# A change to a kernel

A Trainium2 kernel in Tile. Each change is traced through the code before it is run; then its result is given, and at the end why.

## The reference

~~~python
import numpy as np
import jax
import jax.numpy as jnp
def _softmax(x, axis=-1):
    return jax.nn.softmax(x, axis=axis)
def _gelu(x):
    return jax.nn.gelu(x, approximate=True)
def _silu(x):
    return jax.nn.silu(x)
def _sigmoid(x):
    return jax.nn.sigmoid(x)
def _layernorm(x, axis=-1, eps=1e-05):
    m = jnp.mean(x, axis=axis, keepdims=True)
    v = jnp.var(x, axis=axis, keepdims=True)
    return (x - m) / jnp.sqrt(v + eps)
def _scatter_add(tgt, idx, src, axis=0):
    return tgt.at[idx].add(src)
def _segment_sum(src, seg, n):
    return jax.ops.segment_sum(src, seg, n)
kernel_name = 'mk_gnn_preln_d1_gnn_r8_06bf6d'
def setup_inputs(seed: int=0):
    np.random.seed(seed)
    _w = jnp.asarray
    def _rec_inputs():
        import jax
        import jax.numpy as jnp
        _gk = jax.random.key(seed)
        x = -0.0003713 + 1 * jax.random.normal(jax.random.fold_in(_gk, 1), (12500, 256), jnp.float32)
        _s = jax.random.randint(jax.random.fold_in(_gk, 2), (100000,), 0, 12500, jnp.int32)
        _d = jax.random.randint(jax.random.fold_in(_gk, 3), (100000,), 0, 12500, jnp.int32)
        _loop = jnp.arange(12500, dtype=jnp.int32)
        src = jnp.concatenate([_s, _d, _loop])
        dst = jnp.concatenate([_d, _s, _loop])
        _o = jnp.argsort(dst, stable=True)
        src = src[_o]
        dst = dst[_o]
        edge_type_8 = jax.random.randint(jax.random.fold_in(_gk, 12), (212500,), 0, 8, jnp.int32)
        return (x, src, dst, edge_type_8)
    x, src, dst, edge_type_8 = _rec_inputs()
    def _L0_gnn_setup():
        import jax, jax.numpy as jnp
        import numpy as np
        N_NODES = 6250
        N_EDGES = 100000
        IN_FEAT = 256
        OUT_FEAT = 256
        NUM_RELS = 8
        ALPHA = 0.5
        key = jax.random.key(seed)
        k1, k2, k3, k4, k5, k6 = jax.random.split(key, 6)
        x = jax.random.normal(k1, (N_NODES, IN_FEAT), dtype=jnp.float32)
        edge_index = jax.random.randint(k2, (2, N_EDGES), 0, N_NODES, dtype=jnp.int64)
        edge_type = jax.random.randint(k3, (N_EDGES,), 0, NUM_RELS, dtype=jnp.int64)
        gain = float(np.sqrt(2.0))
        lim_w = gain * float(np.sqrt(6.0 / (IN_FEAT + OUT_FEAT)))
        weight = jax.random.uniform(k4, (NUM_RELS, IN_FEAT, OUT_FEAT), dtype=jnp.float32, minval=-lim_w, maxval=lim_w)
        loop_weight = jax.random.uniform(k5, (IN_FEAT, OUT_FEAT), dtype=jnp.float32, minval=-lim_w, maxval=lim_w)
        h_bias = jnp.zeros((OUT_FEAT,), dtype=jnp.float32)
        return {'edge_index': edge_index, 'x': x, 'edge_type': edge_type, 'weight': weight, 'h_bias': h_bias, 'loop_weight': loop_weight}
    _L0_gnn_all = _L0_gnn_setup()
    _L0_gnn_in = {k: v for k, v in _L0_gnn_all.items() if k in ('weight', 'h_bias', 'loop_weight')}
    del _L0_gnn_all
    return {'x': x, 'src': src, 'dst': dst, 'edge_type_8': edge_type_8, 'L0_gnn_weight': _L0_gnn_in['weight'], 'L0_gnn_h_bias': _L0_gnn_in['h_bias'], 'L0_gnn_loop_weight': _L0_gnn_in['loop_weight']}
def reference(x, src, dst, edge_type_8, L0_gnn_weight, L0_gnn_h_bias, L0_gnn_loop_weight):
    import jax
    import jax.numpy as jnp
    def _L0_gnn_ref(edge_index, x, edge_type, weight, h_bias, loop_weight):
        import jax, jax.numpy as jnp
        import numpy as np
        N_NODES = 6250
        N_EDGES = 100000
        IN_FEAT = 256
        OUT_FEAT = 256
        NUM_RELS = 8
        ALPHA = 0.5
        num_nodes = x.shape[0]
        src, dst = (edge_index[0], edge_index[1])
        hx = jnp.einsum('ni,rio->rno', x, weight)
        msg = hx[edge_type, src]
        agg = jax.ops.segment_sum(msg, dst, num_segments=num_nodes)
        node_repr = agg * jnp.asarray(ALPHA, x.dtype) ** 0.5
        node_repr = node_repr + h_bias
        loop_message = x @ loop_weight
        node_repr = node_repr + loop_message * jnp.asarray(1.0 - ALPHA, x.dtype) ** 0.5
        return node_repr
    edge_index = jnp.stack([src, dst])
    h = jnp.maximum(_layernorm(x, axis=-1), 0.0)
    x = x + _L0_gnn_ref(edge_index, h, edge_type_8, L0_gnn_weight, L0_gnn_h_bias, L0_gnn_loop_weight)
    return x
_drawn_inputs = setup_inputs
def setup_inputs(seed=0):
    import zlib
    import numpy as np
    out = dict(_drawn_inputs(seed))
    spreads = {'L0_gnn_h_bias': (0.0, 0.31)}
    factors = {}
    for name, (base, spread) in spreads.items():
        noise = np.random.default_rng([zlib.crc32(name.encode()), seed]).standard_normal(out[name].shape)
        drawn = base * np.exp(spread * noise) if base else spread * noise
        out[name] = jnp.asarray(drawn.astype(out[name].dtype))
    for name, factor in factors.items():
        out[name] = (out[name] * factor).astype(out[name].dtype)
    return out
~~~

## The kernel

This version passes the check below. Parts that the changes do not touch are left out, as marked.

~~~python
import dataclasses
from contextlib import ExitStack
import concourse.bass as bass
import concourse.tile as tile
from concourse import mybir
from concourse.masks import make_identity, make_lower_triangular
from concourse._compat import with_exitstack
F32 = mybir.dt.float32
BF16 = mybir.dt.bfloat16
I32 = mybir.dt.int32
AF = mybir.ActivationFunctionType
ALU = mybir.AluOpType
AX = mybir.AxisListType
PSUM = bass.MemoryType.PSUM
DRAM = bass.MemoryType.DRAM
SYNC_DEP = mybir.DependencyInfo(mybir.DependencyClass.Sync, mybir.DependencyReason.DATA)
DVE = mybir.EngineType.DVE
P = 128
SP = mybir.EngineType.SP
EPS = 1e-5
ALPHA = 0.5
XG = 4
EDGES = 267
LASTS = 22
WIN = 22
REACH = ((0, 22), (4, 18))
GROUP = 128
SLOTS = 6
CLEARED = 3
RING = GROUP * SLOTS
MSGS = 60
AHEAD = 58
QUAD = 4
LEAD = 8
PAIR = 2
LAG = 1
DELAY = 6
REST = 3
BATCH = 4
ROWS = 6
FIRST = 4
SINGLE = 64
FETCH = 3
SOURCES = 16
LATE = 8
PREP = 184
STEP = 2
OPS = 3
REGS = 16
class Plan:
    def __init__(self, N, E):
        U = PAIR * P
        first = P * U
        self.NU = NU = -(-E // U) if E <= first else P + -(-(E - first) // EDGES)
        self.EU = E - (NU - 1) * U if E <= first else E - first - (NU - P - 1) * EDGES
        self.NT = NU * PAIR - (1 if self.EU <= P else 0)
        self.rate = N / E * EDGES
        s = 6.5 * (E / 4) ** 0.5 + EDGES
        lines = [(U, 0), (EDGES, first - P * EDGES)]
        last = (1.1 * EDGES, 1.1 * (first - P * EDGES) - 0.1 * E - 1.5 * EDGES + s)
        self.low = [(a * N / E, (b - s) * N / E) for a, b in [*lines, last]]
        self.high = [(a * N / E, (b + s) * N / E) for a, b in lines]
        self.starts = list(range(0, N, GROUP))
        self.ends = self.starts[1:] + [N]
        self.NG = len(self.starts)
        self.last = [
            min([NU - 1, *(int((e + 2 - b) / a) + 1 for a, b in self.low)]) for e in self.ends]
        self.last[-1] = NU - 1
        self.first = [
            max(0, min(int((s - WIN - 2 - b) / a) for a, b in self.high) - 1) if s else 0
            for s in self.starts]
        self.blocks = [
            [k for k in range(1, -(-NU // P))
             if max(a * P * k + b for a, b in self.low) <= e + 2
             and max(a * min(NU - 1, P * k + P - 1) + b for a, b in self.high) + WIN + LASTS + 2 >= s]
            for s, e in zip(self.starts[::XG], self.starts[XG::XG] + [N])]
        self.typed = min([q for q, b in enumerate(self.blocks) if b], default=len(self.blocks))
        assert XG * self.typed >= SLOTS
def general_path(tc, x, src, dst, etype, bias, out, h32, w, wl, ident):
    nc = tc.nc
    N, D = x.shape
    E = src.shape[0]
    KC = D // P
    R = w.shape[2] // D
    with tc.tile_pool(name="gd", bufs=1, space=DRAM) as gd, \
            tc.tile_pool(name="gc", bufs=1) as gc, \
            tc.tile_pool(name="gs", bufs=1) as gs, \
            tc.tile_pool(name="gp", bufs=1, space=PSUM) as gp:
        hx = gd.tile([N * R, D], F32, name="hx")
        acc = gd.tile([N + P, D], F32, name="gacc")
        before = gc.tile([P, P], F32, name="before")
        make_lower_triangular(nc, before, val=1.0, diag=False)
        spare = gc.tile([P, 1], F32, name="spare")
        nc.gpsimd.iota(spare, pattern=[[0, 1]], base=N, channel_multiplier=1,
                       allow_small_or_imprecise_dtypes=True)
        bias_bc = gc.tile([P, D], F32, name="bias_bc")
        nc.sync.dma_start(
            bias_bc, bass.AP(tensor=bias.tensor, offset=bias.offset, ap=[[0, P], [1, D]]))
        def at(a, start, n):
            return a[start : start + n] if isinstance(start, int) else a[bass.ds(start, n)]
        def nodes(d0, n):
            hr = gs.tile([P, D], F32, name="g_hr")
            nc.sync.dma_start(hr[:n], at(h32, d0, n))
            xr = gs.tile([P, D], F32, name="g_xr")
            nc.sync.dma_start(xr[:n], at(x, d0, n))
            pt = gp.tile([P, KC, P], F32, name="g_pt")
            for c in range(KC):
                nc.tensor.transpose(pt[:, c, :n], hr[:n, c * P : (c + 1) * P], ident[:n, :n])
            ht = gs.tile([P, KC, P], F32, name="g_ht")
            nc.vector.tensor_copy(ht[:, :, :n], pt[:, :, :n])
            ph = gp.tile([P, D], F32, name="g_ph")
# ... lines 112 to 116 left out
            hs = gs.tile([P, R, D], F32, name="g_hs")
            for r in range(R):
                pr = gp.tile([P, D], F32, name="g_pr")
# ... lines 120 to 126 left out
        def edges(e0, n):
            column = [[1, n], [1, 1]]
            c = {}
            for name, a in (("s", src), ("d", dst), ("t", etype)):
                i = gs.tile([P, 1], I32, name=f"g_{name}")
                nc.sync.dma_start(i[:n], at(a, e0, n).rearrange("(p q) -> p q", q=1))
                c[name] = gs.tile([P, 1], F32, name=f"g_{name}f")
                nc.vector.tensor_copy(c[name][:n], i[:n])
            row = gs.tile([P, P], I32, name="g_row")
            nc.sync.dma_start(row[:n, :n], at(dst, e0, n).unsqueeze(0).to_broadcast([n, n]))
            same = gs.tile([P, P], F32, name="g_same")
            nc.vector.tensor_copy(same[:n, :n], row[:n, :n])
            nc.vector.tensor_scalar(same[:n, :n], same[:n, :n], c["d"][:n], None, op0=ALU.is_equal)
            earlier = gs.tile([P, P], F32, name="g_earlier")
            nc.vector.tensor_mul(earlier[:n, :n], same[:n, :n], before[:n, :n])
            moved = gs.tile([P, 1], F32, name="g_moved")
            nc.vector.tensor_reduce(moved[:n], earlier[:n, :n], AX.X, ALU.max)
            away = gs.tile([P, 1], F32, name="g_away")
            nc.vector.tensor_sub(away[:n], spare[:n], c["d"][:n])
            nc.vector.tensor_mul(away[:n], away[:n], moved[:n])
            to = gs.tile([P, 1], I32, name="g_to")
            nc.vector.tensor_add(to[:n], away[:n], c["d"][:n])
            of = gs.tile([P, 1], I32, name="g_of")
            nc.vector.scalar_tensor_tensor(
                of[:n], c["s"][:n], float(R), c["t"][:n], op0=ALU.mult, op1=ALU.add)
            m = gs.tile([P, D], F32, name="g_m")
# ... lines 153 to 155 left out
            ps = gp.tile([P, D], F32, name="g_ps")
            nc.tensor.matmul(ps[:n], same[:n, :n], m[:n], start=True, stop=True)
            ss = gs.tile([P, D], F32, name="g_ss")
# ... lines 159 to 181 left out
):
    nc = tc.nc
    N, D = x.shape
    E = src.shape[0]
    R = weight.shape[0]
    KC = D // P
    C = R * max(n for _, n in REACH)
    assert KC * R * WIN <= 512
    plan = Plan(N, E)
    NT = plan.NT
    U = PAIR * P
    NU = plan.NU
    EU = plan.EU
    NB = -(-NU // P)
    TB, SB = (R - 1).bit_length(), (LASTS - 1).bit_length()
# ... lines 197 to 199 left out
    dram = ctx.enter_context(tc.tile_pool(name="dram", bufs=1, space=DRAM))
    h32 = dram.tile([N, D], F32, name="h32")
    const = ctx.enter_context(tc.tile_pool(name="const", bufs=1))
    ident = const.tile([P, P], F32, name="ident")
    eps = const.tile([P, 1], F32, name="eps")
    ones = const.tile([P, 1], F32, name="ones")
    bias_in = const.tile([P, D], F32, name="bias_in")
    w = const.tile([P, KC, R * D], F32, name="w")
    wl = const.tile([P, KC, D], F32, name="wl")
    low = const.tile([P, NB], F32, name="low")
    high = const.tile([P, NB], F32, name="high")
    counts = const.tile([P, NB], F32, name="counts")
    line = const.tile([P, XG * GROUP], F32, name="line")
    node = const.tile([P, XG], F32, name="node")
    ones_b = const.tile([P, P], BF16, name="ones_b")
    zero = const.tile([P, 1], F32, name="zero")
    flag = const.tile([1, 1], I32, name="flag")
    NK = -(-N // RING)
    wraps = const.tile([P, NK], F32, name="wraps")
    def place_of(t):
        u, i = divmod(t, PAIR)
        return u // P, i, u % P
    with ExitStack() as main:
        ring = main.enter_context(tc.tile_pool(name="ringp", bufs=1))
        acc = ring.tile([P, KC, R, RING + 2 * WIN], F32, name="acc")
        ep = main.enter_context(tc.tile_pool(name="ep", bufs=1))
        rowp = main.enter_context(tc.tile_pool(name="rowp", bufs=ROWS))
        idx = main.enter_context(tc.tile_pool(name="idx", bufs=2))
        cols = main.enter_context(tc.tile_pool(name="cols", bufs=3))
        small = main.enter_context(tc.tile_pool(name="small", bufs=4))
        msgs = main.enter_context(tc.tile_pool(name="msgs", bufs=MSGS // PAIR))
        ohs = main.enter_context(tc.tile_pool(name="ohs", bufs=2 + LEAD // QUAD))
        early = main.enter_context(tc.tile_pool(name="early", bufs=1))
        marks = main.enter_context(tc.tile_pool(name="marks", bufs=1))
        selves = main.enter_context(tc.tile_pool(name="selves", bufs=SLOTS + 1))
        types = main.enter_context(tc.tile_pool(name="types", bufs=2))
        ps_e = main.enter_context(tc.tile_pool(name="ps_e", bufs=4, space=PSUM))
        ps_c = main.enter_context(tc.tile_pool(name="ps_c", bufs=1, space=PSUM))
        fixed = ps_c.tile([P, 512], F32, name="fixed")
# ... lines 239 to 241 left out
        ps_d = main.enter_context(tc.tile_pool(name="ps_d", bufs=1, space=PSUM))
        ps_o = main.enter_context(tc.tile_pool(name="ps_o", bufs=1, space=PSUM))
        outs = [ps_o.tile([P, 2, D], F32, name=f"po{i}") for i in range(2)]
# ... lines 245 to 249 left out
        def load_indices(b):
# ... lines 251 to 256 left out
            for name, a, more in (("s", src, 0), ("d", dst, 1 if b else 0), ("t", etype, 0)):
                n = ep.tile([P, EDGES + 1], I32, name=f"nat_{name}")
# ... lines 259 to 272 left out
        def turned(got, cols, to):
            def turn():
                pt = ps_d.tile([P, 512], F32, tag="pt", name="ptr")
                for i in range(PAIR):
                    half = slice(i * P, (i + 1) * P)
                    nc.tensor.transpose(pt[:, half], got[cols][:, half], ident)
                nc.vector.tensor_copy(to(), pt[:, :U])
            return [turn]
        def work_tile(got, name, tag, dtype=F32, n=EDGES):
            got[name] = ep.tile([P, n], dtype, tag=f"work{tag}", name=name)
            return got[name]
        def compacted(got, bit, bits):
            def step(k):
                m = work_tile(got, "moves", 5, I32)
                nc.vector.tensor_single_scalar(m, packed, 1 << (bit + k), op=ALU.bitwise_and)
                nc.vector.copy_predicated(
                    packed[:, : EDGES - (1 << k)], m[:, 1 << k :], packed[:, 1 << k :])
            return [lambda k=k: step(k) for k in range(bits)]
        def kept_sources(b, got):
            def keep():
                single[b] = idx.tile([P, P], I32, name="single")
                nc.vector.tensor_copy(single[b], got["sf"][:, P:U])
            return [] if b == 0 else [keep]
        def sources(b, got):
            if b == 0:
                def copy():
                    nc.vector.tensor_copy(work_tile(got, "sf", 2)[:, :U], got["s"][:, :U])
                return [copy, *turned(
                    got, "sf", lambda: gidx.setdefault(b, idx.tile([P, U], I32, name="gidx")))]
            def rises():
                nc.vector.tensor_tensor(
                    work_tile(got, "rise", 0), got["d"][:, 1:], got["d"][:, :EDGES], op=ALU.subtract)
            def stays():
                nc.vector.tensor_scalar(
                    work_tile(got, "stay", 1), got["rise"], 0.0, None, op0=ALU.is_equal)
                firsts[b] = small.tile([P, 1], F32, name="firsts")
                nc.vector.tensor_copy(firsts[b], got["d"][:, 0:1])
            def shifts():
                nc.vector.scalar_tensor_tensor(
                    work_tile(got, "code", 2), got["d"][:, :EDGES], firsts[b], got["stay"],
                    op0=ALU.subtract, op1=ALU.mult)
            def codes():
                nc.vector.scalar_tensor_tensor(
                    got["code"], got["code"], float(R), got["t"][:, :EDGES], op0=ALU.mult, op1=ALU.add)
            def packs():
                nc.vector.scalar_tensor_tensor(
                    packed, got["s"][:, :EDGES], float(1 << (TB + SB)), got["code"],
                    op0=ALU.mult, op1=ALU.add)
            def unpacks():
                nc.vector.tensor_single_scalar(
                    work_tile(got, "from", 5, I32)[:, :U], packed[:, :U], TB + SB,
                    op=ALU.logical_shift_right)
                nc.vector.tensor_scalar(
                    work_tile(got, "sf", 2)[:, :U], got["from"][:, :U], 0.0, float(N - 1),
                    op0=ALU.max, op1=ALU.min)
                nc.vector.tensor_single_scalar(
                    work_tile(got, "rest", 3, I32)[:, :U], packed[:, :U], (1 << (TB + SB)) - 1,
                    op=ALU.bitwise_and)
            return [rises, stays, shifts, codes, packs, *compacted(got, TB, SB), unpacks,
                    *turned(got, "sf", lambda: gidx.setdefault(b, idx.tile([P, U], I32, name="gidx"))),
                    *kept_sources(b, got)]
        def last_edges(b, got):
            if b == 0:
                return []
            def selves_():
                nc.vector.tensor_tensor(
                    work_tile(got, "same", 5), got["s"][:, :EDGES], got["d"][:, :EDGES], op=ALU.is_equal)
            def ends():
                nc.vector.scalar_tensor_tensor(
                    work_tile(got, "end", 4), got["rise"], 1.0, got["same"],
                    op0=ALU.is_equal, op1=ALU.mult)
            def moves():
                nc.vector.scalar_tensor_tensor(
                    got["rise"], got["d"][:, :EDGES], firsts[b], line[:, :EDGES],
                    op0=ALU.subtract, op1=ALU.subtract)
            def codes():
                nc.vector.scalar_tensor_tensor(
                    got["rise"], got["rise"], -2.0 * R, got["t"][:, :EDGES], op0=ALU.mult, op1=ALU.add)
            def packs():
                nc.vector.scalar_tensor_tensor(
                    packed, got["rise"], 1.0, got["end"],
                    op0=ALU.add, op1=ALU.mult)
            def number():
                got["ends"] = small.tile([P, 1], F32, name="number")
                nc.vector.tensor_reduce(got["ends"], got["end"], AX.X, ALU.add)
                stops[b] = small.tile([P, 1], F32, name="ends")
                nc.vector.tensor_tensor(stops[b], firsts[b], got["ends"], op=ALU.add)
            def kept():
                nc.vector.tensor_single_scalar(
                    work_tile(got, "kinds", 5, I32)[:, :LASTS], packed[:, :LASTS], 2 * R - 1,
                    op=ALU.bitwise_and)
                loops[b] = small.tile([P, 2, LASTS + 2], BF16, name="loops")
                nc.vector.scalar_tensor_tensor(
                    loops[b][:, 0, :LASTS], line[:, :LASTS], got["ends"], got["kinds"][:, :LASTS],
                    op0=ALU.is_lt, op1=ALU.mult)
            def begins():
                first = small.tile([P, 2], I32, name="parts")
                for i, m in enumerate((~255 & (1 << 24) - 1, 255)):
                    nc.vector.tensor_single_scalar(
                        first[:, i : i + 1], got["d"][:, 0:1], m, op=ALU.bitwise_and)
                nc.vector.tensor_copy(loops[b][:, 0, LASTS:], first)
                nc.vector.tensor_scalar(
                    loops[b][:, 1, :], loops[b][:, 0, :], -1.0, None, op0=ALU.mult)
            return [selves_, ends, moves, codes, packs, number,
                    *compacted(got, TB + 1, (EDGES - 1).bit_length()), kept, begins]
        def columns(b, got):
            halves = [(slice(i * P, (i + 1) * P), o, n) for i, (o, n) in enumerate(REACH)]
            def bases():
                if b == 0:
                    firsts[b] = got["d"][:, 0:1]
                got["base"] = small.tile([P, 1], F32, name="base")
                nc.vector.tensor_scalar(
                    got["base"], firsts[b], low[:, b : b + 1], high[:, b : b + 1],
                    op0=ALU.max, op1=ALU.min)
            def plain():
                nc.vector.tensor_scalar(
                    work_tile(got, "col", 2)[:, :U], got["d"][:, :U], got["base"], None,
                    op0=ALU.subtract)
            def plain_from():
                work_tile(got, "there", 1)
                for h, o, _ in halves:
                    nc.vector.tensor_scalar(
                        got["there"][:, h], got["col"][:, h], float(o), None, op0=ALU.is_ge)
            def plain_to():
                nc.vector.scalar_tensor_tensor(
                    got["there"][:, :U], got["col"][:, :U], float(WIN), got["there"][:, :U],
                    op0=ALU.is_lt, op1=ALU.mult)
            def plain_typed():
                nc.vector.scalar_tensor_tensor(
                    got["col"][:, :U], got["col"][:, :U], float(R), got["t"][:, :U],
                    op0=ALU.mult, op1=ALU.add)
            def plain_final():
                for h, o, _ in halves:
                    nc.vector.scalar_tensor_tensor(
                        got["col"][:, h], got["col"][:, h], float(1 - R * o), got["there"][:, h],
                        op0=ALU.add, op1=ALU.mult)
            def plain_sum():
                nc.vector.tensor_reduce(
                    counts[:, b : b + 1], got["there"][:, :U], AX.X, ALU.add)
            def offs():
                got["off"] = small.tile([P, 1], F32, name="off")
                nc.vector.tensor_tensor(got["off"], firsts[b], got["base"], op=ALU.subtract)
                got["add"] = small.tile([P, PAIR], F32, name="add")
                for i, (_, o, _) in enumerate(halves):
                    nc.vector.tensor_scalar(
                        got["add"][:, i : i + 1], got["off"], float(R), float(1 - R * o),
                        op0=ALU.mult, op1=ALU.add)
            def fits():
                got["fit"] = small.tile([P, 1], F32, name="fit")
                nc.vector.tensor_scalar(got["fit"], got["off"], 0.0, None, op0=ALU.is_ge)
                nc.vector.scalar_tensor_tensor(
                    got["fit"], got["off"], float(WIN), got["fit"], op0=ALU.is_le, op1=ALU.mult)
            def number():
                got["stays"] = small.tile([P, 1], F32, name="stays")
                nc.vector.tensor_reduce(got["stays"], got["stay"], AX.X, ALU.add)
            def there():
                nc.vector.tensor_scalar(
                    work_tile(got, "there", 1)[:, :U], line[:, :U], got["stays"], None, op0=ALU.is_lt)
            def moved():
                work_tile(got, "col", 2)
                for i, (h, _, _) in enumerate(halves):
                    nc.vector.tensor_scalar(
                        got["col"][:, h], got["rest"][:, h], got["add"][:, i : i + 1], 0.0,
                        op0=ALU.add, op1=ALU.max)
            def to():
                for h, _, n in halves:
                    nc.vector.scalar_tensor_tensor(
                        got["there"][:, h], got["col"][:, h], float(n * R), got["there"][:, h],
                        op0=ALU.is_le, op1=ALU.mult)
            def final():
                nc.vector.tensor_tensor(
                    got["col"][:, :U], got["col"][:, :U], got["there"][:, :U], op=ALU.mult)
            def valid():
                nc.vector.tensor_scalar(
                    got["there"][:, :U], got["col"][:, :U], 0.0, None, op0=ALU.is_gt)
            def sum_():
                got["valid"] = small.tile([P, 1], F32, name="valid")
                nc.vector.tensor_reduce(got["valid"], got["there"][:, :U], AX.X, ALU.add)
            def all_():
                nc.vector.scalar_tensor_tensor(
                    got["valid"], got["ends"], float(LASTS), got["valid"], op0=ALU.min, op1=ALU.add)
                nc.vector.tensor_tensor(
                    counts[:, b : b + 1], got["valid"], got["fit"], op=ALU.mult)
            if b == 0:
                return [
                    bases, plain, plain_from, plain_to, plain_typed, plain_final, plain_sum, *turned(
                        got, "col", lambda: col.setdefault(b, cols.tile([P, U], F32, name="cols")))]
            return [bases, offs, fits, number, there, moved, to, final, valid, sum_, all_,
                    *turned(got, "col", lambda: col.setdefault(b, cols.tile([P, U], F32, name="cols")))]
        def places(b, got):
            def wraps_():
                got["wrapped"] = small.tile([P, NK], F32, name="wrapped")
                nc.vector.tensor_scalar(
                    got["wrapped"], wraps, got["base"][:, 0:1], None, op0=ALU.is_lt)
            def turns():
                got["turns"] = small.tile([P, 1], F32, name="turns")
                nc.vector.tensor_reduce(got["turns"], got["wrapped"], AX.X, ALU.add)
            def position():
                got["pos"] = small.tile([P, 1], F32, name="pos")
                nc.vector.scalar_tensor_tensor(
                    got["pos"], got["turns"], float(-RING), got["base"][:, 0:1],
                    op0=ALU.mult, op1=ALU.add)
            def turn():
                pt = ps_d.tile([P, 512], F32, tag="pt", name="ptr")
                nc.tensor.transpose(pt[0:1, :P], got["pos"], ident)
                place[b] = small.tile([1, P], I32, name="offs")
                nc.vector.tensor_copy(place[b], pt[0:1, :P])
            return [wraps_, turns, position, turn]
        def verdict(got):
            def count():
                got["count"] = small.tile([P, 1], F32, name="count")
                nc.vector.tensor_reduce(got["count"], counts, AX.X, ALU.add)
            def compare():
                pt = ps_d.tile([P, 512], F32, tag="pt", name="ptr")
                nc.tensor.matmul(pt[0:1, 0:1], got["count"], ones, start=True, stop=True)
                nc.vector.tensor_scalar(flag, pt[0:1, 0:1], float(E), None, op0=ALU.not_equal)
            def load():
                state["general"] = nc.values_load(flag[0:1, 0:1], min_val=0, max_val=1)
            return [count, compare, load]
        place = {}
        def prepare(b):
            got = {}
            return [
                lambda: got.update(load_indices(b)), *sources(b, got), *last_edges(b, got),
                *columns(b, got), *places(b, got), *(verdict(got) if b == NB - 1 else [])]
        pieces = []
        for d in range(0, N, XG * P):
# ... lines 500 to 503 left out
        def rows_of(a, i):
            d, k, n = pieces[i]
            return a[d : d + k * n].rearrange("(k p) d -> p k d", p=n)
        def moments(rows_, n, k, name):
            stats = small.tile([P, BATCH, 6], F32, name=f"{name}stats")
            mv = small.tile([P, BATCH, 2], F32, name=f"{name}mv")
# ... lines 510 to 513 left out
            rstd = small.tile([P, BATCH], F32, name=f"{name}rstd")
            nc.scalar.activation(rstd[:n, :k], mv[:n, :k, 1], AF.Sqrt, bias=eps[:n], scale=1.0)
            shift = small.tile([P, BATCH], F32, name=f"{name}shift")
            def after():
                nc.vector.reciprocal(rstd[:n, :k], rstd[:n, :k])
                nc.vector.scalar_tensor_tensor(
                    shift[:n, :k], mv[:n, :k, 0], -1.0, rstd[:n, :k], op0=ALU.mult, op1=ALU.mult)
                for j in range(k):
                    nc.scalar.activation(
                        rows_[j], rows_[j], AF.Relu, bias=shift[:n, j : j + 1], scale=rstd[:n, j : j + 1])
            return after
        xts = {}
        def load_rows(i):
            if i < len(pieces):
                _, k, n = pieces[i]
                xts[i] = rowp.tile([P, XG, D], F32, tag="rows", name="xt")
                nc.sync.dma_start(xts[i][:n, :k, :], rows_of(x, i))
        def norm_rows(i):
            d, k, n = pieces[i]
            xt = xts.pop(i)
            after = moments([xt[:n, j, :] for j in range(k)], n, k, "n_")
            def rest():
                after()
                nc.sync.dma_start(rows_of(h32, i), xt[:n, :k, :])
                load_rows(i + ROWS - 2)
            return rest
        def gather(t):
            if t % PAIR == 0:
                both = msgs.tile([P, PAIR, D], F32, name="msg")
# ... lines 543 to 558 left out
        def load_sources(t, r0):
            b, _, u = place_of(t)
            _, vals = nc.values_load_multi_w_load_instructions(
                single[b][u : u + 1, r0 : r0 + SOURCES], engines=[SP], min_val=0, max_val=N - 1,
                skip_runtime_bounds_check_because="clamped to the table where they are computed")
            for i, v in reversed(list(enumerate(vals))):
                fetches.insert(0, lambda i=i, v=v: nc.sync.dma_start(
                    msg[t][r0 + i : r0 + i + 1, :], h32[bass.ds(v, 1), :]))
        def fetch(n):
            for _ in range(min(n, len(fetches))):
                fetches.pop(0)()
        def onehots(t):
            n = min(QUAD, NT - t)
            o = ohs.tile([P, QUAD // PAIR, PAIR, C], F32, tag="oh", name="oh")
# ... lines 573 to 584 left out
        def load_offsets(u0):
            n = min(REGS, NU - u0)
            b, q = divmod(u0, P)
            _, vals = nc.values_load_multi_w_load_instructions(
                place[b][0:1, q : q + n], engines=[DVE], min_val=0, max_val=RING - 1,
                skip_runtime_bounds_check_because="clamped to the ring where it is computed")
            for i, v in enumerate(vals):
                offsets[u0 + i] = v
        def edge_sums(t):
            m, o = msg.pop(t), oh.pop(t)
            if t % PAIR == 0:
                bank = ps_e.tile([P, 512], F32, name="ps")
# ... lines 597 to 608 left out
        def add_sums(u, ps):
            a = acc[:, :, :, bass.ds(offsets.pop(u), WIN)]
            a = dataclasses.replace(a, dep_tracking_offset=order)
            ps = ps.rearrange("p c (d r) -> p c r d", r=R)
            i = nc.vector.tensor_tensor(a, a, ps, op=ALU.add)
            added[u] = i.ins
            for g in range(1, plan.NG):
                if plan.first[g] == u:
                    assert not plan.first[g] or (g, "slot") in zeroed
                    for k in [k for k in zeroed if k[0] == g or k[1] == "wrap"]:
                        tc.add_manual_dep(
                            i.ins, zeroed.pop(k).name, SYNC_DEP, reason="columns are empty")
        def clear(g):
            s0 = g % SLOTS * GROUP
            a = acc[:, :, :, s0 : s0 + GROUP].rearrange("p c r d -> p (c r) d")
            i = nc.scalar.activation(a, zero.unsqueeze(2).to_broadcast([P, KC * R, GROUP]), AF.Copy)
            zeroed[g, "slot"] = i.ins
        def turn_nodes(g, pool):
            n = plan.ends[g] - plan.starts[g]
            rows_ = got["h", g // XG][:, g % XG, :]
            pst = ps_d.tile([P, 512], F32, tag="pt", name="pst")
            pst = pst[:, : KC * P].rearrange("p (c d) -> p c d", c=KC)
            for c in range(KC):
                nc.tensor.transpose(
                    pst[:, c, :n], rows_[:n, c * P : (c + 1) * P], ident[:n, :n])
            got["self", g] = pool.tile([P, KC, GROUP], F32, name="self_t")
            copy = nc.scalar.activation(got["self", g][:, :, :n], pst[:, :, :n], AF.Copy)
            return pst, copy.ins
        def begin(g):
# ... lines 638 to 642 left out
            for r in range(R):
# ... lines 644 to 646 left out
                if r == 0:
                    tc.add_manual_dep(i.ins, copy.name, SYNC_DEP, reason="one reader at a time")
            zeroed[g, "slot"] = i.ins
        def mark(q):
            while any(b not in loops for b in plan.blocks[q]):
                background.pop(0)[1]()
            marked[q] = []
            for k, b in enumerate(plan.blocks[q]):
                m = marks.tile([P, 2, XG * GROUP], BF16, tag=f"mark{k}", name="mark")
                for i, edge in enumerate((firsts[b], stops[b])):
                    nc.vector.tensor_scalar(
                        m[:, i, :], line, edge, float(-plan.starts[XG * q]),
                        op0=ALU.subtract, op1=ALU.is_ge)
                marked[q].append((b, m))
        def find_types(q):
            pt = ps_d.tile([P, 512], F32, tag="pt", name="ptt")
# ... lines 663 to 669 left out
            place_ = small.tile([P, XG], F32, name="place_")
            nc.vector.tensor_scalar(
                place_, pt[:, :, LASTS], float(-plan.starts[XG * q]), None, op0=ALU.add)
            nc.vector.tensor_tensor(place_, place_, pt[:, :, LASTS + 1], op=ALU.add)
            nc.vector.tensor_tensor(place_, node, place_, op=ALU.subtract)
            one = small.tile([P, XG, LASTS], F32, name="one")
            nc.vector.tensor_tensor(
                one, line[:, :LASTS].unsqueeze(1).to_broadcast([P, XG, LASTS]),
                place_.unsqueeze(2).to_broadcast([P, XG, LASTS]), op=ALU.is_equal)
            nc.vector.tensor_tensor(one, one, pt[:, :, :LASTS], op=ALU.mult)
            kinds = small.tile([P, XG], F32, name="kinds")
            nc.vector.tensor_reduce(kinds, one, AX.X, ALU.add)
            marked[q] = marks.tile([P, XG * GROUP], BF16, name="diagonal")
            for g in range(XG):
                nc.scalar.activation(
                    marked[q][:, g * GROUP : (g + 1) * GROUP], ident, AF.Copy,
                    scale=kinds[:, g : g + 1])
        def spread_types(q):
            pt = ps_d.tile([P, 512], F32, tag="pt", name="ptt")
            nc.tensor.matmul(pt, ones_b, marked.pop(q), start=True, stop=True)
            typed[q] = types.tile([P, XG * GROUP], BF16, name="types")
            nc.scalar.activation(typed[q], pt, AF.Copy)
        got = {}
        def load_groups(name, table, q):
            if XG * q >= plan.NG:
                return
            d0, d1 = plan.starts[XG * q], plan.ends[min(plan.NG, XG * (q + 1)) - 1]
            full, rest = divmod(d1 - d0, P)
            rows_ = got[name, q] = rowp.tile([P, XG, D], F32, tag="rows", name=f"{name}r")
            if full:
                nc.sync.dma_start(
                    rows_[:, :full, :],
                    table[d0 : d0 + full * P].rearrange("(k p) d -> p k d", p=P))
            if rest:
                nc.sync.dma_start(rows_[:rest, full, :], table[d0 + full * P : d1])
        def group_ahead(g):
            q, k = divmod(g, XG)
            def load(q):
                load_groups("x", x, q)
                if q < plan.typed:
                    load_groups("h", h32, q)
            work = []
            if g == 0:
                work.append((0.0, lambda: load(0)))
            if q < plan.typed:
                work.append((0.4, lambda: turn_nodes(g, early)))
            if k == XG - 2:
                work.append((0.0, lambda: load(q + 1)))
            return work
        def wrap(g):
            i = nc.vector.tensor_add(
                acc[:, :, :, 0:WIN], acc[:, :, :, 0:WIN], acc[:, :, :, RING : RING + WIN])
            tc.add_manual_dep(i.ins, added[plan.last[g]].name, SYNC_DEP, reason="sums complete")
            nc.vector.memset(acc[:, :, :, RING : RING + WIN], 0.0)
        def group_work(g):
            d0, n = plan.starts[g], plan.ends[g] - plan.starts[g]
            s0 = g % SLOTS * GROUP
            first_dep = [True]
            def product(r, c):
                if (r, c) == (R, 0):
                    got["out", g] = outs[g % 2][:, 0, :]
                if r == R:
                    lhs, rhs = got["self", g][:, c, :n], wl[:, c, :]
                else:
                    lhs, rhs = acc[:, c, r, s0 : s0 + n], w[:, c, r * D : (r + 1) * D]
                i = nc.tensor.matmul(got["out", g][:n], lhs, rhs, start=(r == R and c == 0),
                                     stop=(r == R - 1 and c == KC - 1))
                if (r, c) == (R, 0) and g < 2:
                    tc.add_manual_dep(i.ins, done["bias"], SYNC_DEP, reason="one engine at a time")
                if r < R and first_dep[0]:
                    first_dep[0] = False
                    tc.add_manual_dep(i.ins, added[plan.last[g]].name, SYNC_DEP, reason="sums complete")
            def finish():
                q, k = divmod(g, XG)
                rows_ = got["x", q]
                nc.vector.tensor_add(rows_[:n, k, :], rows_[:n, k, :], outs[g % 2][:n, 1, :])
                nc.vector.tensor_add(rows_[:n, k, :], rows_[:n, k, :], got["out", g][:n])
                if XG * (q + 1) >= plan.NG:
                    nc.sync.dma_start(out[d0 : d0 + n], rows_[:n, k, :])
                elif k == XG - 1:
                    first = plan.starts[XG * q]
                    nc.sync.dma_start(
                        out[first : d0 + n].rearrange("(k p) d -> p k d", p=P), rows_)
                b = g + SLOTS
                q, k = divmod(b, XG)
                if b < plan.NG:
                    if q < plan.typed:
                        clear(b)
                    else:
                        begin(b)
                if q + 1 >= plan.typed and XG * (q + 1) < plan.NG:
                    if k == XG // 4:
                        load_groups("h", h32, q + 1)
                    if k == XG - 2:
                        mark(q + 1)
                    if k == XG - 1:
                        done["late"].append((done["tile"] + REST, lambda: find_types(q + 1)))
                        done["late"].append((done["tile"] + 2 * REST, lambda: spread_types(q + 1)))
            def last():
                done["late"].append((done["tile"] + REST, finish))
            work = []
            for r in [R, *range(R)]:
                for c in range(KC):
                    work.append((0.55, lambda r=r, c=c: product(r, c)))
            work.append((0.0, last))
            return work
        with tc.manual_schedule():
# ... lines 777 to 781 left out
            iota_i = marks.tile([P, XG * GROUP], I32, tag="mark0", name="iota_i")
            nc.gpsimd.iota(iota_i, pattern=[[1, XG * GROUP]], base=0, channel_multiplier=0)
            node_i = small.tile([P, XG], I32, name="node_i")
            nc.gpsimd.iota(node_i, pattern=[[GROUP, XG]], base=0, channel_multiplier=1)
            tid = small.tile([P, NB], I32, name="tid")
            nc.gpsimd.iota(tid, pattern=[[P, NB]], base=0, channel_multiplier=1)
            for k in range(NK):
                nc.gpsimd.memset(wraps[:, k : k + 1], (k + 1) * RING - 0.5)
# ... lines 790 to 792 left out
            nc.vector.memset(zero, 0.0)
            head = len(sources(0, {}))
            for f in load[1 : 1 + head]:
                f()
            for t in range(min(AHEAD, NT)):
                gather(t)
            for bound, lines in ((low, plan.low), (high, plan.high)):
                whole = small.tile([P, NB], I32, name="whole")
                f = small.tile([P, NB], F32, name="bound_f")
                nc.vector.tensor_scalar(f, tid, *lines[0], op0=ALU.mult, op1=ALU.add)
                for a, b in lines[1:]:
                    other = small.tile([P, NB], F32, name="bound_o")
                    nc.vector.tensor_scalar(other, tid, a, b, op0=ALU.mult, op1=ALU.add)
                    nc.vector.tensor_max(f, f, other)
                nc.vector.tensor_scalar(
                    whole, f, 0.0, float(max(0, N - WIN)), op0=ALU.max, op1=ALU.min)
                nc.vector.tensor_copy(bound, whole)
            nc.vector.tensor_copy(line, iota_i)
# ... lines 811 to 820 left out
            def load_weights():
                nc.sync.dma_start(
                    bias_in, bass.AP(tensor=bias.tensor, offset=bias.offset, ap=[[0, P], [1, D]]))
                for c in range(KC):
                    nc.sync.dma_start(
                        w[:, c, :].rearrange("p (r o) -> p r o", r=R),
                        weight[:, c * P : (c + 1) * P, :].rearrange("r p o -> p r o"))
                    nc.sync.dma_start(wl[:, c, :], loop_weight[c * P : (c + 1) * P, :])
            def scale_weights():
                for o in outs:
                    i = nc.vector.tensor_copy(o[:, 1, :], bias_in)
                done["bias"] = i.ins.name
                for c in range(KC):
                    nc.scalar.mul(w[:, c, :], w[:, c, :], scale)
                    nc.scalar.mul(wl[:, c, :], wl[:, c, :], loop_scale)
                done["weights"] = True
            def norms_end(t):
                state["h32"] = t + AHEAD
                load_weights()
                background.append((t + 6, scale_weights))
                background.sort(key=lambda a: a[0])
            def blocks_ahead(t):
                for b in range(1, NB):
                    if t == max(0, U * b - PREP):
                        for k, f in enumerate(prepare(b)):
                            background.append((t + STEP * (k // OPS), f))
                        background.sort(key=lambda a: a[0])
            def batch(t):
                ts = [t + i for i in range(BATCH) if kind.get(t + i) == "x"]
                return [moments([msg[i] for i in ts], P, len(ts), "e_")] if ts else []
# ... lines 851 to 867 left out
            for t in range(NT):
# ... lines 869 to 894 left out
                if t % (PAIR * REGS) == 0 and t // PAIR + REGS < NU:
                    load_offsets(t // PAIR + REGS)
                ps = edge_sums(t)
                while background and background[0][0] <= t:
# ... lines 899 to 901 left out
                budget = total = 0.0
                for _, until, c, _ in queue:
                    total += c
                    budget = max(budget, total / max(1, until - t) + 1e-9)
                while queue and (budget > 0 and t >= queue[0][0] or t >= queue[0][1]):
                    _, _, c, f = queue.pop(0)
                    budget -= c
                    f()
                if t % PAIR == PAIR - 1 or t == NT - 1:
                    waiting.append((t // PAIR, ps))
                while waiting and (len(waiting) > LAG or t == NT - 1):
                    u, ps = waiting.pop(0)
                    add_sums(u, ps)
                    while (next_group < plan.NG and plan.last[next_group] <= u
                           and (done["weights"] or (NT <= 400 and done["norm"] == len(pieces)))):
                        g = next_group
                        while background and NT <= 400:
                            background.pop(0)[1]()
                        until = PAIR * (plan.first[g + SLOTS] - 3) - REST if g + SLOTS < plan.NG else NT - 1
                        ready = t + max(0, min(DELAY, NT - 1 - t - 2 * DELAY))
                        until = max(ready, min(until, ready + int(GROUP / plan.rate * PAIR)))
                        if g and g % SLOTS == 0:
                            wrap(g)
                        work = [] if g else group_ahead(0)
                        work += group_work(g)
                        if g + 1 < plan.NG:
                            work[-8:-8] = group_ahead(g + 1)
                        for c, f in work:
                            queue.append((ready, until, c, f))
                        next_group += 1
            while background:
                background.pop(0)[1]()
            while queue or late:
                if late:
                    late.pop(0)[1]()
                else:
                    queue.pop(0)[3]()
    with tc.If(state["general"]):
        general_path(tc, x, src, dst, etype, bias, out, h32, w, wl, ident)
_INS = ['x', 'src', 'dst', 'edge_type_8', 'L0_gnn_weight', 'L0_gnn_h_bias', 'L0_gnn_loop_weight']
def kernel(**inputs):
# ... lines 943 to 949 left out
    for name in _INS:
        a = _np.ascontiguousarray(inputs[name])
        arrays[f"in_{name}_dram"] = a
        args.append(nc.dram_tensor(f"in_{name}_dram", a.shape, _mybir.dt.from_np(a.dtype), kind="ExternalInput").ap())
    shape = tuple(inputs["x"].shape)
    args.append(nc.dram_tensor("out_0_dram", shape, _mybir.dt.float32, kind="ExternalOutput").ap())
# ... lines 956 to 960 left out
~~~

## The check

Each version is built for the chip and then run in the instruction-level simulator with its race detector on. The run must end, and the outputs must be finite and agree with the reference within bounds. A version can fail by a data race, a semaphore race, a deadlock, NaN or inf, wrong values, a read of memory that it has not written, or a refusal by the build. The simulator fills memory that was never written with NaN and refuses most reads of bytes that still belong to an earlier tile. Tile gives a tile its slot at its first write; tiles of one tag take their slots in the order in which the code first writes them, while other ready work may be reordered; a deadlock over slots is found when the kernel is built. The race detector takes semaphore waits and drains, with what follows from them, as order. Queue order serves between TensorE's matmuls and transposes, except in the row-tile case below; on another engine it does not order a compute instruction's write after an earlier compute instruction's read, whatever the distance. It also counts as data races, when nothing orders them, two engines on one PSUM bank and 32-partition quadrant, reads included; two matmuls from different row tiles of one tiling mode into one bank and quadrant; and two Pool instructions in which different Q7 cores both read or both write the same 16 partitions, the cores being counted from each operand's start partition. A wait on an engine's compute instruction covers its earlier compute instructions. Most reads of SBUF or PSUM bytes last written under another tensor's name are refused, padding included.

## Change 1, to the kernel above

~~~diff
--- before.py
+++ after.py
@@ -60,7 +60,8 @@
         last = (1.1 * EDGES, 1.1 * (first - P * EDGES) - 0.1 * E - 1.5 * EDGES + s)
         self.low = [(a * N / E, (b - s) * N / E) for a, b in [*lines, last]]
         self.high = [(a * N / E, (b + s) * N / E) for a, b in lines]
-        self.starts = list(range(0, N, GROUP))
+        self.pad = -N % GROUP
+        self.starts = [0, *range(GROUP - self.pad, N, GROUP)]
         self.ends = self.starts[1:] + [N]
         self.NG = len(self.starts)
         self.last = [
@@ -214,7 +215,7 @@
     ones_b = const.tile([P, P], BF16, name="ones_b")
     zero = const.tile([P, 1], F32, name="zero")
     flag = const.tile([1, 1], I32, name="flag")
-    NK = -(-N // RING)
+    NK = -(-(N + plan.pad) // RING)
     wraps = const.tile([P, NK], F32, name="wraps")
     def place_of(t):
         u, i = divmod(t, PAIR)
@@ -463,15 +464,16 @@
             def wraps_():
                 got["wrapped"] = small.tile([P, NK], F32, name="wrapped")
                 nc.vector.tensor_scalar(
-                    got["wrapped"], wraps, got["base"][:, 0:1], None, op0=ALU.is_lt)
+                    got["wrapped"], wraps, got["base"][:, 0:1], float(-RING),
+                    op0=ALU.is_lt, op1=ALU.mult)
             def turns():
                 got["turns"] = small.tile([P, 1], F32, name="turns")
                 nc.vector.tensor_reduce(got["turns"], got["wrapped"], AX.X, ALU.add)
             def position():
                 got["pos"] = small.tile([P, 1], F32, name="pos")
                 nc.vector.scalar_tensor_tensor(
-                    got["pos"], got["turns"], float(-RING), got["base"][:, 0:1],
-                    op0=ALU.mult, op1=ALU.add)
+                    got["pos"], got["turns"], float(plan.pad), got["base"][:, 0:1],
+                    op0=ALU.add, op1=ALU.add)
             def turn():
                 pt = ps_d.tile([P, 512], F32, tag="pt", name="ptr")
                 nc.tensor.transpose(pt[0:1, :P], got["pos"], ident)
@@ -693,15 +695,18 @@
         def load_groups(name, table, q):
             if XG * q >= plan.NG:
                 return
-            d0, d1 = plan.starts[XG * q], plan.ends[min(plan.NG, XG * (q + 1)) - 1]
-            full, rest = divmod(d1 - d0, P)
+            gs = range(XG * q, min(plan.NG, XG * (q + 1)))
             rows_ = got[name, q] = rowp.tile([P, XG, D], F32, tag="rows", name=f"{name}r")
-            if full:
+            first = gs[0]
+            if plan.ends[first] - plan.starts[first] < P:
                 nc.sync.dma_start(
-                    rows_[:, :full, :],
-                    table[d0 : d0 + full * P].rearrange("(k p) d -> p k d", p=P))
-            if rest:
-                nc.sync.dma_start(rows_[:rest, full, :], table[d0 + full * P : d1])
+                    rows_[: plan.ends[first], 0, :], table[: plan.ends[first]])
+                first += 1
+            k = first - gs[0]
+            if k < len(gs):
+                nc.sync.dma_start(
+                    rows_[:, k : len(gs), :],
+                    table[plan.starts[first] : plan.ends[gs[-1]]].rearrange("(k p) d -> p k d", p=P))
         def group_ahead(g):
             q, k = divmod(g, XG)
             def load(q):
@@ -723,7 +728,7 @@
             nc.vector.memset(acc[:, :, :, RING : RING + WIN], 0.0)
         def group_work(g):
             d0, n = plan.starts[g], plan.ends[g] - plan.starts[g]
-            s0 = g % SLOTS * GROUP
+            s0 = (d0 + plan.pad) % RING
             first_dep = [True]
             def product(r, c):
                 if (r, c) == (R, 0):
@@ -744,7 +749,7 @@
                 rows_ = got["x", q]
                 nc.vector.tensor_add(rows_[:n, k, :], rows_[:n, k, :], outs[g % 2][:n, 1, :])
                 nc.vector.tensor_add(rows_[:n, k, :], rows_[:n, k, :], got["out", g][:n])
-                if XG * (q + 1) >= plan.NG:
+                if q == 0 or XG * (q + 1) >= plan.NG:
                     nc.sync.dma_start(out[d0 : d0 + n], rows_[:n, k, :])
                 elif k == XG - 1:
                     first = plan.starts[XG * q]
@@ -786,7 +791,7 @@
             tid = small.tile([P, NB], I32, name="tid")
             nc.gpsimd.iota(tid, pattern=[[P, NB]], base=0, channel_multiplier=1)
             for k in range(NK):
-                nc.gpsimd.memset(wraps[:, k : k + 1], (k + 1) * RING - 0.5)
+                nc.gpsimd.memset(wraps[:, k : k + 1], (k + 1) * RING - plan.pad - 0.5)
             nc.vector.memset(eps, EPS)
             nc.vector.memset(ones, 1.0)
             nc.vector.memset(ones_b, 1.0)
@@ -917,7 +922,7 @@
                         g = next_group
                         while background and NT <= 400:
                             background.pop(0)[1]()
-                        until = PAIR * (plan.first[g + SLOTS] - 3) - REST if g + SLOTS < plan.NG else NT - 1
+                        until = PAIR * (plan.first[g + SLOTS] - 3) - REST if g + SLOTS < plan.NG else NT + 2
                         ready = t + max(0, min(DELAY, NT - 1 - t - 2 * DELAY))
                         until = max(ready, min(until, ready + int(GROUP / plan.rate * PAIR)))
                         if g and g % SLOTS == 0:
~~~

### Trace

**Step 1. The hunks in order.**
- `Plan`: `starts` becomes `[0, *range(GROUP - self.pad, N, GROUP)]`, so the first group is short instead of the last. `ends`, `NG`, `last`, `first`, `blocks` and `typed` follow.
- `NK` counts ring turns over `N + plan.pad`; the `wraps` shape follows.
- `wraps_`/`position`: the comparison is multiplied by -RING, the sum is now an offset, and `plan.pad` is added.
- `load_groups`: row DMAs are split with the short group first.
- `group_work`: `s0 = (d0 + plan.pad) % RING`.
- `finish`: groups of q = 0 are stored one by one.
- `wraps` memsets: thresholds are lowered by `plan.pad`.
- `until` for the last groups becomes `NT + 2`.

**Step 2. Group bounds.** N = 12500 = 97·128 + 84, so pad = 44. `range(84, 12500, 128)` has 97 entries, which makes NG = 98 as before. Starts run 0, 84, 212, 340, …, 12372; sizes are 84 and then 128 throughout, the last group being 12372 to 12500. `NK` is ceil(12544/768) = 17, and the old value was ceil(12500/768) = 17. No shape grows.

**Step 3. Ring positions.** `wraps[k]` is 768(k+1) − 44.5. For an integer base, `wraps < base` holds when base + 44 ≥ 768(k+1). Each hit contributes −768 through `op1=ALU.mult`. `turns` is the sum, and `(turns + 44) + base` is (base + 44) mod 768.
Base 0 gives 44. Base 723 gives 767 with no hit, since 723.5 < 723 is false. Base 724 gives one hit and position 0. Base 12478 (the cap N − WIN) gives 12522 − 12288 = 234. The range 0..767 meets `max_val=RING - 1`, and a window ends at 788 at most, inside 812 columns. All values are exact in fp32. The pointer scalar followed by an immediate is the form `mark` already uses with both operands in SBUF.

**Step 4. Do readers use the same columns?** Group 0 has `s0` = 44 and reads 44..127. Group 1 has (84 + 44) % 768 = 128; group 6 has 768 % 768 = 0; group 97 has 12416 % 768 = 128, which is 97 % 6 · 128. For every g ≥ 1 this equals `g % SLOTS * GROUP`, the expression in `clear`. `clear` and `begin` are called only with b = g + 6, so the odd group 0 never goes through them. `clear(6)` covers columns 0..127, a superset of group 0's.

**Step 5. Does `wrap` still pair the right columns?** Group 6 starts at node 724, padded 768, so columns 768..789 are its first 22 nodes. `g % SLOTS == 0` and the add into 0:WIN remain correct; the same holds for 12, 18, …. Closed by 84 + 128(g−1) + 44 = 128g.

**Step 6. `load_groups`.** q = 0: `rows_[:84, 0, :]` comes from `table[:84]`, then `rows_[:, 1:4, :]` from `table[84:468]`, 384 = 3·128 rows. Middle q = 12: the first group is full, k = 0, 512 rows. Last q = 24: groups 96 and 97, `table[12244:12500]`, 256 rows into `rows_[:, 0:2, :]`. Are the unwritten partitions 84..127 of column 0 read? `turn_nodes(0, early)` uses `rows_[:n, ...]`, `ident[:n, :n]` and `[:, :, :n]`; `product` uses `[:, c, :n]` and `[:n]`; `finish` uses `[:n]`. All have n = 84, so no unwritten bytes are touched.

**Step 7. Stores.** For q = 0 the four stores cover 0:84, 84:212, 212:340, 340:468. For q = 1..23 the store takes `out[first : d0 + n]`, exactly 512 rows. For q = 24 there are two single stores. Output rows are covered once. A store of column k and the next add into column k+1 use disjoint bytes.

**Step 8. Self-loop types.** NU = 802. The low bound at unit 128 is about 1824 nodes. Ends of q are now 468, 980, 1492, 2004, so `typed` = 3, the same as with 2048. The assertion needs 4·3 ≥ 6. `mark` and `find_types` subtract `plan.starts[XG * q]` and use node offsets 0..511, valid for q ≥ 3 since groups there are contiguous.
`mark` pops background until the blocks are in `loops`; could the list run dry? Block 2 first appears at q = 7 (3834 ≤ 4054), marked after g = 20, whose last unit is 181, tile about 365; block 2 is queued at tile 328. Block 6 first appears at q = 23, marked after g = 84, last unit 702, tile about 1407, against 1352. Block 1: g = 4, last unit 47, tile about 97, against 72. Each is queued in time.

**Step 9. `assert not plan.first[g] or (g, "slot") in zeroed`.** In steady state, the distance from end of g to start of g+6 is still 640 nodes, leaving about 24 units. At the front the dates move: first[6] was 41 and is now int((724−24−103.8)/15.06) − 1 = 38. `add_sums(38)` runs at tile 79 and `clear(6)` must be emitted earlier. `until` for group 0 is 67; with a late start, `until` equals `ready`, the work is done in about one tile and `finish` follows REST = 3 tiles later. So the weights must be scaled by about tile 69 (formerly 75). When `norms_end` fires lies in lines left out. Likewise first[3] moves to 13, and the initial clearing is left out. Nothing printed shows either date missed.

**Step 10. Tail and `outs`.** Group 95 is queued at tile 1579 with `until` 1601. Group 96's last unit is 796, tile 1595, `until` min(1605, 1611) = 1605. At tile 1596 the divisor for group 96 is 9, and `max(1, until - t)` rules out a zero division. Group 97 is queued at 1602 and drained after the loop. It writes `outs[1]`, read by `finish` of 95: the drain takes `late` before `queue`, so that read is issued first. Group 96 against 94: `finish(94)` is due near tile 1590. `added[801]` exists for group 97 because `add_sums` precedes its queueing.

**Step 11. Weighing.** The new mapping agrees among writer, clearer, wrapper and reader. The riskiest new access is group 0's off-slot read `acc[:, c, r, 44:128]`, closed by `s0 = (d0 + plan.pad) % RING` against `position`'s added pad. The remaining doubt is the three-unit earlier deadline for `clear(6)`, which depends on left-out timing and would be a build refusal. The forecast is a pass.

Verdict before the run: it passes the check (chance of passing: 82 in 100).

### Result

The version passed the check. It also gave the right result on a Trainium2 chip.

## Why change 1 passed

A near version gave wrong values:

~~~text
output 0 (12500, 256): relative error 8.061e-02 (under 2e-2 is asked for); farthest at (39, 146): 1.4994018077850342 for -15.594051361083984
~~~

From that version to this one:

~~~diff
--- before.py
+++ after.py
@@ -729,5 +729,5 @@
         def group_work(g):
             d0, n = plan.starts[g], plan.ends[g] - plan.starts[g]
-            s0 = g % SLOTS * GROUP
+            s0 = (d0 + plan.pad) % RING
             first_dep = [True]
             def product(r, c):
~~~

Padding shifts the ring. `position` places a window at (base + 44) mod 768, so node 0 sits in column 44, and group 0's 84 nodes occupy columns 44 to 127. The product must read there. `s0 = (d0 + plan.pad) % RING` gives 44 for group 0. For g ≥ 1 it gives (84 + 128(g−1) + 44) mod 768 = 128g mod 768, exactly what `g % SLOTS * GROUP` gives. Only group 0 separates the two expressions, and the same full-slot formula stays valid in `clear`.

The near version kept `s0 = g % SLOTS * GROUP`, so group 0 read columns 0 to 83. Node 39 then took column 39 instead of 83. Columns 0 to 43 are padding that no early window reaches, likely still zero (the initial clearing is left out). Nodes 44 to 83 took the sums of nodes 0 to 39. The message fits: its farthest element is row 39, inside group 0, and 8.061e-02 is close to sqrt(84/12500) = 0.082, about what 84 wholly wrong rows of 12500 would give (an estimate, not run).

The deciding rule comes from the code: reader and writer of `acc` must use one mapping from node to column.

The trace in hindsight. Steps 3 and 4 decided it: Step 3 has `position` put base 0 at column 44, and Step 4 works out the reader's `s0` for groups 0, 1, 6 and 97.

Step 4 overreaches: "called only with b = g + 6". `finish` reaches only b ≥ 6, yet `plan.first[3]` is 13, so the assertion needs `(3, "slot")` in `zeroed`; left-out lines must set it.

Step 9: "`until` for group 0 is 67" omits the cap `ready + int(GROUP / plan.rate * PAIR)`, which is ready + 16; 67 holds only when ready lies between 51 and 67.

Step 9's dates for the weights and the first clearing rest on left-out lines; the pass settles that doubt for this input. The other counts recompute.

To carry over. When a shift is added to a ring's positions, compute the writer's and reader's columns for the irregular first group as well as for full ones, because an old slot formula can agree everywhere else.
